# A change to a kernel

A Trainium2 kernel in raw Bass. Each change is traced through the code before it is run; then its result is given, and at the end why.

## The inputs

The reference program's inputs, by name, type and shape:

~~~text
x: float32 [2048, 128]
adj: float32 [2048, 2048]
L0_gnn_W_proj: float32 [128, 128]
L0_gnn_b_proj: float32 [128]
L0_gnn_W_gcn: float32 [128, 128]
L0_gnn_b_gcn: float32 [128]
L0_ffn_Wg: float32 [128, 8]
L0_ffn_bg: float32 [8]
L0_ffn_bias: float32 [8]
L0_ffn_W1: float32 [8, 128, 256]
L0_ffn_b1: float32 [8, 256]
L0_ffn_W2: float32 [8, 256, 128]
L0_ffn_b2: float32 [8, 128]
L1_gnn_w: float32 [128, 128]
L1_ffn_ln1_w: float32 [128]
L1_ffn_ln2_w: float32 [128]
L1_ffn_wq: float32 [128, 128]
L1_ffn_wk: float32 [64, 128]
L1_ffn_wv: float32 [64, 128]
L1_ffn_wo: float32 [128, 128]
L1_ffn_router_w: float32 [8, 128]
L1_ffn_w1: float32 [8, 341, 128]
L1_ffn_w2: float32 [8, 128, 341]
L1_ffn_w3: float32 [8, 341, 128]
~~~

## The kernel

This version passes the check below. Parts that the changes do not touch are left out, as marked.

~~~python
from contextlib import ExitStack
import concourse.bass as bass
from concourse import mybir
F32 = mybir.dt.float32
F16 = mybir.dt.float16
BF16 = mybir.dt.bfloat16
I32 = mybir.dt.int32
ALU = mybir.AluOpType
ACT = mybir.ActivationFunctionType
AX_X = mybir.AxisListType.X
P = 128
T = 2048
D = 128
NT = T // P
CW = 512
NC = T // CW
TPC = CW // P
# ... lines 18 to 26 left out
H1 = 341
KS1 = [(0, 128), (128, 128), (256, 85)]
NH = 4
NKV = 2
HD = 32
SX = 32.0
SW = 256.0
SH = 8.0
SQ = 8.0
STAGE = 99
class Chain:
    def __init__(self, eng, sem):
        self.eng, self.sem, self.done, self.here = eng, sem, 0, 0
# ... lines 40 to 55 left out
def program(nc, x_in, adj_t, adj_in, w_proj, b_proj, w_gcn, b_gcn, f0_wg, f0_bg, f0_bias, f0_w1, f0_b1,
            f0_w2, f0_b2, g1_w, ln1, ln2, wq, wk, wv, wo, w_router, f1_w1, f1_w2, f1_w3, cos_t, sin_t, out):
    with ExitStack() as ctx:
        def sb(name, shape, dt=F32):
            return ctx.enter_context(nc.sbuf_tensor(name, shape, dt))
        def sem(name):
            return ctx.enter_context(nc.semaphore(name))
        A = sb("A", [P, NT, T])
        x = sb("x", [P, NT, D])
        xn = sb("xn", [P, NT, D])
        G = sb("G", [P, NT, D])
        R = sb("R", [P, 5 * T])
        xT = sb("xT", [P, T])
        ident = sb("ident", [P, P])
        ones = sb("ones", [P, 32])
        ones_b = sb("ones_b", [P, 32], BF16)
        neg_half = sb("neg_half", [P, NT])
        rev = sb("rev", [P, NT, 8])
        wmat = sb("wmat", [P, 3, P])
# ... lines 75 to 80 left out
        mv = sb("mv", [P, NT, 2])
        ve = sb("ve", [P, NT])
        rstd = sb("rstd", [P, NT])
        rd = sb("rd", [P, NT])
        dis = sb("dis", [P, NT])
# ... lines 86 to 89 left out
        factor = sb("factor", [P, 4])
# ... lines 91 to 117 left out
        G16 = G[:, :, :].rearrange("p t d -> p (t d)").bitcast(F16)
        xh, xl = G16[:, 0:T], G16[:, T:2 * T]
        assert o <= 5 * T
# ... lines 121 to 126 stand in the diff
        wq32, wk32, wv32, wo32, wr32 = (R[:, o + a:o + b] for a, b in ((0, 128), (128, 192), (192, 256), (256, 384), (384, 392)))
        o += 392
# ... lines 129 to 187 stand in the diff
        ps = ctx.enter_context(nc.psum_tensor("ps", [P, 8, CW], F32))
        s_x = [sem(f"x_chunk{g}_loaded") for g in range(NC)]
# ... lines 190 to 193 left out
        s_cpool = sem("pool_steps")
        s_dve = sem("vector_steps")
        s_acts = sem("scalar_steps")
        s_var = sem("variance_ready")
        s_rstd = sem("rstd_ready")
# ... lines 199 to 253 left out
        s_agg1 = sem("gnn1_aggregated")
        s_hagg = sem("gnn1_aggregate_copied")
        s_z = sem("gnn1_product")
        s_zn = sem("gnn1_negative_part")
        s_ez = sem("gnn1_exp_ready")
        s_x3 = sem("gnn1_added")
        s_attw = sem("attention_weights_loaded")
        s_attws = sem("attention_weights_split")
        s_hn = sem("attention_rows_ready")
        s_qp = sem("query_product")
        s_kp = sem("key_product")
        s_vp = sem("value_product")
        s_qr = sem("query_rotated")
        s_kr = sem("key_rotated")
        s_qhi = sem("query_high_ready")
        s_khi = sem("key_high_ready")
        s_V = sem("values_ready")
# ... lines 271 to 277 stand in the diff
        s_st = sem("scores_ready")
        s_p = sem("probabilities_ready")
        s_pv = sem("probabilities_used")
        s_od = sem("attention_sums_copied")
        s_yT = sem("attention_output_ready")
# ... lines 283 to 286 left out
        s_tr1 = sem("layer1_rows_transposed")
        s_thi = sem("layer1_high_ready")
        s_tlo = sem("layer1_low_ready")
# ... lines 290 to 295 left out
        s_tail = sem("expert1_tail_rows_cleared")
# ... lines 297 to 300 left out
        s_ghi = sem("hidden1_high")
# ... lines 302 to 309 left out
        def max_units(c):
            return [("max", t, h, b) for t in range(TPC * c, TPC * c + TPC) for h in range(NH) for b in range(c + 1)]
        def neg_units(c):
            return [("neg", c, h) for h in range(NH)]
        def filled_by_pe(what):
            return what[0] in ("max", "neg", "out", "tr", "logit")
        after = {2: ("out",), 3: ("rows",), 4: ("tr",), 6: ("logit",)}
# ... lines 317 to 319 left out
        for what in max_units(0) + neg_units(0):
# ... lines 321 to 339 left out
        TAIL_BANK = 7
        EARLY, LATE = slice(0, NT - TPC), slice(NT - TPC, NT)
# ... lines 342 to 347 stand in the diff
        small = [
            (wmat[:, 2, :], g1_w), (cols[:, 1:2], b_gcn), (cols[:, 2:3], ln1), (cols[:, 3:4], ln2),
# ... lines 350 to 372 left out
        def _(sp):
# ... lines 374 to 398 left out
            if STAGE >= 3:
                sp.wait_ge(s_add0, E0 * NC + 2)
                for dst, src in ((cos_sb, cos_t), (sin_sb, sin_t)):
                    for h in range(NH):
                        sp.dma_start(dst[HD * h:HD * h + HD, :], src).then_inc(s_attw, 16)
                for dst, src in ((wq32, wq), (wk32, wk), (wv32, wv), (wo32, wo), (wr32, w_router)):
                    sp.dma_start(dst, src).then_inc(s_attw, 16)
            def load_expert1(s, e):
                sp.dma_start(v13[:, s, 0, :], f1_w1[bass.ds(e, 1), :, :].rearrange("a p h -> (a p) h")).then_inc(s_ld1[s], 16)
                sp.dma_start(v13[:, s, 1, :], f1_w3[bass.ds(e, 1), :, :].rearrange("a p h -> (a p) h")).then_inc(s_ld1[s], 16)
                sp.dma_start(v2[:, s, 0:2, :], f1_w2[bass.ds(e, 1), 0:2 * P, :].rearrange("a (k p) d -> (a p) k d", p=P)
                             ).then_inc(s_ld1[s], 16)
# ... lines 411 to 427 stand in the diff
                        load_expert1(s, 2 * i + s)
                for g in range(NC):
                    sp.wait_ge(s_add1, (E1 - 1) * NC + g + 1 + 2)
                    sp.dma_start(out[:, TPC * g:TPC * g + TPC, :], x[:, TPC * g:TPC * g + TPC, :]).then_inc(s_out, 16)
                sp.wait_ge(s_out, 16 * NC)
            else:
                if STAGE == 1:
                    sp.wait_ge(s_x1, NC)
                elif STAGE == 2:
                    sp.wait_ge(s_add0, E0 * NC + 2)
# ... lines 438 to 442 left out
        def _(pool):
# ... lines 444 to 462 left out
            for j in range(1, NT):
                pool.wait_ge(s_A[j], 16)
                pool.tensor_tensor(asum, A[:, 0, :] if j == 1 else asum, A[:, j, :], ALU.add).then_inc(s_asum, 1)
                pool.wait_ge(s_asum, j)
            if STAGE >= 2:
                for g in range(NC):
                    inverse_root(NC + g + 1, g)
# ... lines 470 to 476 stand in the diff
                times(st_w1[:, s], st_w1[:, s], 0)
                chain(times(flat0(st_w2, s), flat0(st_w2, s), 0))
# ... lines 479 to 483 left out
                pool.tensor_tensor(w1l[:, s], st_w1[:, s], w1h[:, s], ALU.subtract).then_inc(s_w1s, 1)
                chain(times(flat0(w2h, s), flat0(st_w2, s), 1))
                pool.tensor_tensor(w2l[:, s], st_w2[:, s], w2h[:, s], ALU.subtract).then_inc(s_w2, 1)
# ... lines 487 to 494 left out
            pool.tensor_tensor(dis[:, :], sm[:, 11, :], neg_half[:, :], ALU.pow).then_inc(s_dis, 1)
# ... lines 496 to 510 stand in the diff
                                     pattern=[[-1, P]], channel_multiplier=1))
# ... lines 512 to 520 stand in the diff
                chain(pool.tensor_tensor(rstd[:, w], ve[:, w], neg_half[:, 0:TPC], ALU.pow))
                chain(pool.tensor_tensor(rd[:, w], rstd[:, w], rstd[:, w], ALU.mult))
                chain(pool.tensor_tensor(rd[:, w], rd[:, w], mv[:, w, 1], ALU.mult))
# ... lines 524 to 538 stand in the diff
            split_expert1(0, 1, None)
            split_expert1(1, 1, None)
            for g in range(NC):
                w = slice(TPC * g, TPC * g + TPC)
                pool.wait_ge(s_ms, g + 1)
                pool.tensor_tensor(rd[:, w], ve[:, w], neg_half[:, 0:TPC], ALU.pow).then_inc(s_r2, 1)
# ... lines 545 to 551 left out
        def _(act):
# ... lines 553 to 588 left out
            def relu(i, gg, k):
# ... lines 590 to 593 left out
                act.activation(h32[:, u % 4, :], ps[:, H_BANKS[u % 4], :], ACT.Relu, bias=b1[:, s, k:k + 1],
                               scale=1.0 / (SX * SW))
                act.activation(hh_hi[:, gg % 4, k, :], ps[:, H_BANKS[u % 4], :], ACT.Relu, bias=b1s[:, s, k:k + 1],
                               scale=SH / (SX * SW)).then_inc(s_relu, 1)
# ... lines 598 to 615 left out
            if STAGE < 3:
                return
            def aggregate_copy(c):
# ... lines 619 to 650 stand in the diff
            def router_exp(n, w):
                act.wait_ge(s_route, n * ROUTE_STEPS + 2)
                act.activation(lg1[:, 2, w], lg1[:, 1, w], ACT.Exp).then_inc(s_re, 1)
            for n, (c, j) in enumerate(steps):
                t0 = max(0, P * (j - TPC * c))
                for pair in range(2):
# ... lines 657 to 659 left out
                    act.activation(Pb[:, n % 2, 2 * pair:2 * pair + 2, t0:CW], ps[:, 2 * pair:2 * pair + 2, t0:CW], ACT.Exp,
                                   scale=1.0 / (SQ * SQ * float(HD) ** 0.5)).then_inc(s_p, 1)
# ... lines 662 to 666 left out
                if last_step(c, j):
                    act.wait_ge(s_pv, n + 1)
                    act.activation(o_sb, ps[:, 6, :], ACT.Copy)
                    act.activation(d_sb, ps[:, 7, :], ACT.Copy).then_inc(s_od, 1)
            act.sem_inc(s_silu, 3)
            def silu(i, u):
# ... lines 673 to 676 left out
                act.activation(silu_sb[0:r, k, :], ps[0:r, k, :], ACT.Silu, scale=1.0 / (SX * SW)).then_inc(s_silu, 1)
            def high_hidden(i, u):
                gg, k = u // 3, u % 3
# ... lines 680 to 686 stand in the diff
                high_hidden(0, u - 1)
# ... lines 688 to 697 left out
        def _(pe):
# ... lines 699 to 843 left out
            if STAGE < 3:
                return
# ... lines 846 to 919 stand in the diff
                    pe.wait_ge(s_m, c + 1)
                    for q in range(TPC):
                        last = pe.matmul(ps[KQ:KQ + 1, bank, P * q:P * q + P], m16[:, h, q:q + 1], ident_h[:, :],
                                         start=True, stop=True)
                elif what[0] == "out":
# ... lines 925 to 932 stand in the diff
                    for q in range(TPC):
                        last = pe.transpose(ps[:, bank, P * q:P * q + P], G[:, TPC * c + q, :], ident[:, :])
                else:
                    c = what[1]
                    pe.wait_ge(s_rmf, unit_no[("tr", c)] + 1)
                    for q in range(TPC):
                        t = TPC * c + q
                        for m, (a, b) in enumerate(((th, 0), (tl, 0), (th, 1))):
                            last = pe.matmul(ps[:, bank, 8 * q:8 * q + 8], a[:, P * t:P * t + P], watt[:, b, WR:WR + 8],
                                             start=(m == 0), stop=(m == 2))
                last.then_inc(s_rm, 1)
            def scores(n, h):
# ... lines 945 to 947 left out
                t0 = max(0, P * k)
                if first_step(c, j):
                    pe.wait_ge(s_rmf, unit_no[("neg", c, NH - 1)] + 1)
                if n and h % 2 == 0:
                    pe.wait_ge(s_p, 2 * (n - 1) + pair + 1)
# ... lines 953 to 960 stand in the diff
                c, j = steps[n]
                t0 = max(0, P * (j - TPC * c))
                pe.wait_ge(s_p, 2 * n + 2)
                if first_step(c, j) and c:
# ... lines 965 to 980 stand in the diff
                todo = [what for what in units_at[step] if filled_by_pe(what)]
                ends = last_step(*step) and n + 1 < len(steps)
                parts = [4, 5, 6, 7, 0, 1, 2, 3] if ends else list(range(8))
                among = 4 if ends else 8
                done = 0
                for turn, part in enumerate(parts):
# ... lines 987 to 989 left out
                    done = upto
# ... lines 991 to 995 left out
            def hidden1(i, gg):
# ... lines 997 to 999 left out
                for k, (k0, r) in enumerate(KS1):
                    u = 3 * gg + k
                    for m, (free, ready) in enumerate(((s_silu, s_h1), (s_hh, s_h3))):
# ... lines 1003 to 1006 left out
                        last.then_inc(ready, 1)
            def output1(i, gg):
# ... lines 1009 to 1013 left out
                for q in range(TPC):
# ... lines 1015 to 1021 stand in the diff
            pe.wait_ge(s_rmf, unit_no[("logit", NC - 2)] + 1)
            hidden1(0, 0)
            unit(("out", NC - 1))
# ... lines 1025 to 1029 left out
            pe.wait_ge(s_rmf, unit_no[("logit", NC - 1)] + 1)
# ... lines 1031 to 1040 left out
        def _(dve):
# ... lines 1042 to 1044 left out
            def statistics(g, src):
                for t in range(TPC * g, TPC * g + TPC):
                    last = dve.bn_stats(bst[:, t, :], src[:, t, :])
                chain(last)
                for t in range(TPC * g, TPC * g + TPC):
                    last = dve.bn_aggr(mv[:, t, :], bst[:, t, :])
                chain(last)
                dve.tensor_scalar(ve[:, TPC * g:TPC * g + TPC], mv[:, TPC * g:TPC * g + TPC, 1], EPS_LN, None,
                                  ALU.add).then_inc(s_var, 1)
            def normalise(n, g, src, dst):
                dve.wait_ge(s_rstd, n)
                for t in range(TPC * g, TPC * g + TPC):
                    last = dve.tensor_scalar(dst[:, t, :], src[:, t, :], mv[:, t, 0:1], rstd[:, t:t + 1], ALU.subtract, ALU.mult)
                last.then_inc(s_xn, 1)
# ... lines 1059 to 1237 left out
            if STAGE >= 4:
                dve.wait_ge(s_attw, 16 * (2 * NH + 5))
# ... lines 1240 to 1242 left out
                for part in range(2):
                    for a, b, n in ((WQ, WQR, NH), (WK, WKR, NKV)):
                        w = HD * n
                        src = watt[:, part, a:a + w].rearrange("p (h s d) -> p h s d", h=n, s=2)
                        dst = watt[:, part, b:b + w].rearrange("p (h s d) -> p h s d", h=n, s=2)
# ... lines 1248 to 1301 stand in the diff
                at = n * ROUTE_STEPS + step
                logits, exps, eq, key = lg1[:, 0, w], lg1[:, 2, w], lg1[:, 1, w], lg1[:, 8, w]
# ... lines 1304 to 1309 left out
                if step == 0:
                    dve.wait_ge(s_rmf, unit_no[("logit", (w.stop - 1) // TPC)] + 1)
# ... lines 1312 to 1344 left out
            def unit(what):
                if filled_by_pe(what):
                    n, bank = unit_no[what], unit_bank(what)
                    dve.wait_ge(s_rm, n + 1)
                if what[0] == "max":
                    _, t, h, b = what
                    width = P * (t % TPC + 1) if b == t // TPC else CW
                    dve.reduce_max(pm[:, h, t % TPC, b:b + 1], ps[:, bank, 0:width], AX_X).then_inc(s_rmf, 1)
                    c = t // TPC
                    if what == max_units(c)[-1]:
                        dve.wait_ge(s_rmf, n + 1)
                        chain(dve.reduce_max(m32[:, :, :], pm[:, :, :, 0:c + 1], AX_X))
                        dve.tensor_scalar(m16[:, :, :], m32[:, :, :], -1.0 / 16.0, None, ALU.mult).then_inc(s_m, 1)
# ... lines 1358 to 1364 stand in the diff
                    dve.tensor_tensor(rows(xn, c), ps[:, bank, :], rows(xn, c), ALU.add).then_inc(s_rmf, 1)
                    dve.wait_ge(s_rmf, n + 1)
# ... lines 1367 to 1373 left out
                    dve.scalar_tensor_tensor(out=ve[:, w], in0=ve[:, w], scalar=EPS_RMS, in1=mv[:, w, 1], op0=ALU.add,
                                             op1=ALU.add).then_inc(s_ms, 1)
# ... lines 1376 to 1397 left out
            def normalised(c, part):
                w = slice(P * part, P * part + P)
                if part < TPC:
                    if part == 0:
                        dve.wait_ge(s_od, c + 1)
# ... lines 1403 to 1412 stand in the diff
                    while part <= TPC and what[0] == "out":
                        normalised(c - 1, part)
                        part += 1
# ... lines 1416 to 1419 left out
                if last_step(c, j):
                    part = 0
# ... lines 1422 to 1426 left out
            def hidden(i, u):
# ... lines 1428 to 1432 left out
                dve.scalar_tensor_tensor(out=g32[0:r, u % 6, :], in0=ps[0:r, 3 + k, :], scalar=SH / (SX * SW),
                                         in1=silu_sb[0:r, k, :], op0=ALU.mult, op1=ALU.mult).then_inc(s_hh, 1)
            def low_hidden(i, u):
# ... lines 1436 to 1442 stand in the diff
                if isinstance(i, int) and 8 * i + gg == 0:
                    weight_column(0, 0, EARLY)
# ... lines 1445 to 1516 left out
~~~

## The check

Each version is built for the chip and then run in the instruction-level simulator with its race detector on. The run must end, and the outputs must be finite and agree with the reference within bounds. A version can fail by a data race, a semaphore race, a deadlock, NaN or inf, wrong values, a read of memory that it has not written, or a refusal by the build. The simulator fills memory that was never written with NaN and refuses most reads of bytes that still belong to an earlier tile. The race detector takes semaphore waits and drains, with what follows from them, as order. Queue order serves between TensorE's matmuls and transposes, except in the row-tile case below; on another engine it does not order a compute instruction's write after an earlier compute instruction's read, whatever the distance. It also counts as data races, when nothing orders them, two engines on one PSUM bank and 32-partition quadrant, reads included; two matmuls from different row tiles of one tiling mode into one bank and quadrant; and two Pool instructions in which different Q7 cores both read or both write the same 16 partitions, the cores being counted from each operand's start partition. A wait on an engine's compute instruction covers its earlier compute instructions. Most reads of SBUF or PSUM bytes last written under another tensor's name are refused, padding included.

## Change 1, to the kernel above

~~~diff
--- before.py
+++ after.py
@@ -121,6 +121,7 @@
         hagg = R[:, 0:2 * CW].rearrange("p (b t) -> p b t", b=2)
         zs = R[:, 2 * CW:4 * CW].rearrange("p (b t) -> p b t", b=2)
         ez = R[:, 4 * CW:6 * CW].rearrange("p (b t) -> p b t", b=2)
+        frow = R[:, 6 * CW:8 * CW].rearrange("p (b t) -> p b t", b=2)
         cos_sb = R[:, 2 * T:3 * T]
         sin_sb = R[:, 3 * T:4 * T]
         o = 4 * T
@@ -129,59 +130,51 @@
         watt = R[:, o:o + 456].bitcast(F16).rearrange("p (s n) -> p s n", s=2)
         WQ, WQR, WK, WKR, WV, WR = 0, 128, 256, 320, 384, 448
         o += 456
-        AF = A[:, :, :].rearrange("p j t -> p (j t)")
+        A16 = A[:, :, :].bitcast(F16)
         KQ = 3 * HD
-        Qs = AF[:, 0:NH * T // 2].bitcast(F16).rearrange("p (h t) -> p h t", h=NH)
-        a = NH * T // 2
-        Ks = AF[:, a:a + NKV * T // 2].bitcast(F16).rearrange("p (h t) -> p h t", h=NKV)
-        a += NKV * T // 2
-        Pb = AF[:, a:a + 2 * NH * CW].rearrange("p (b h t) -> p b h t", b=2, h=NH)
-        a += 2 * NH * CW
-        V = AF[:, a:a + NT * NKV * HD].rearrange("p (t d) -> p t d", t=NT)
-        a += NT * NKV * HD
-        yT = AF[:, a:a + T]
-        a += T
-        q16 = AF[:, a:a + T].bitcast(F16).rearrange("p (s t) -> p s t", s=2)
-        a += T
-        k16 = AF[0:NKV * HD, a:a + T].bitcast(F16).rearrange("p (s t) -> p s t", s=2)
-        a += T
-        rope = AF[:, a:a + 6 * CW].rearrange("p (n t) -> p n t", n=6)
-        a += 6 * CW
-        o_sb = AF[:, a:a + CW]
-        d_sb = AF[:, a + CW:a + 2 * CW]
-        r_sb = AF[:, a + 2 * CW:a + 3 * CW]
-        a += 3 * CW
-        pm = AF[:, a:a + NH * TPC * NC].rearrange("p (h q b) -> p h q b", h=NH, q=TPC)
-        a += NH * TPC * NC
-        m32 = AF[:, a:a + 16].rearrange("p (h q) -> p h q", h=NH)
-        m16 = AF[:, a + 16:a + 24].bitcast(F16).rearrange("p (h q) -> p h q", h=NH)
-        a += 24
-        ident_b = AF[:, a:a + 64].bitcast(BF16)
-        ident_h = AF[:, a + 64:a + 128].bitcast(F16)
-        mask_ts = AF[:, a + 128:a + 192].bitcast(BF16)
-        mask_st = AF[:, a + 192:a + 256].bitcast(BF16)
-        a += 256
-        v13 = AF[:, a:a + 4 * H1].rearrange("p (s m h) -> p s m h", s=2, m=2)
-        a += 4 * H1
-        v2 = AF[:, a:a + 2 * 3 * D].rearrange("p (s k d) -> p s k d", s=2, k=3)
-        a += 6 * D
-        v13h = AF[:, a:a + 2 * H1].bitcast(F16).rearrange("p (s m h) -> p s m h", s=2, m=2)
-        a += 2 * H1
-        v13l = AF[:, a:a + 2 * H1].bitcast(F16).rearrange("p (s m h) -> p s m h", s=2, m=2)
-        a += 2 * H1
-        v2h = AF[:, a:a + 3 * D].bitcast(F16).rearrange("p (s k d) -> p s k d", s=2, k=3)
-        a += 3 * D
-        v2l = AF[:, a:a + 3 * D].bitcast(F16).rearrange("p (s k d) -> p s k d", s=2, k=3)
-        a += 3 * D
-        assert a <= NT * T
-        a = 0
-        silu_sb = AF[:, a:a + 3 * CW].rearrange("p (b t) -> p b t", b=3)
-        a += 3 * CW
-        g32 = AF[:, a:a + 6 * CW].rearrange("p (b t) -> p b t", b=6)
-        a += 6 * CW
-        g_hi = AF[:, a:a + 6 * CW].bitcast(F16).rearrange("p (b k t) -> p b k t", b=4, k=3)
-        a += 6 * CW
-        g_lo = AF[:, a:a + 6 * CW].bitcast(F16).rearrange("p (b k t) -> p b k t", b=4, k=3)
+        def slot(c, j, n=1):
+            return A[:, j:j + n, CW * c:CW * c + CW]
+        def half(c, j, k):
+            return A16[:, j, 2 * CW * c + CW * k:2 * CW * c + CW * k + CW]
+        def queries(c, h):
+            return half(c, h // 2, h % 2)
+        def keys(c, kv):
+            return half(c, 2, kv)
+        def values(t, kv):
+            o = CW * (t // TPC) + NKV * HD * (t % TPC) + HD * kv
+            return A[:, 3, o:o + HD]
+        def q16(c, part):
+            return half(c, 4, part)
+        def k16(c, part):
+            return half(c, 5, part)[0:NKV * HD]
+        rope = slot(0, 6, 6)
+        yT = slot(1, 6, 4)
+        o_sb, d_sb, r_sb = (A[:, j, CW:2 * CW] for j in (10, 11, 12))
+        Pb = slot(3, 6, 8).rearrange("p (b h) t -> p b h t", b=2)
+        o = 3 * CW
+        pm = A[:, 15, o:o + NH * TPC * NC].rearrange("p (h q b) -> p h q b", h=NH, q=TPC)
+        o += NH * TPC * NC
+        m32 = A[:, 15, o:o + 16].rearrange("p (h q) -> p h q", h=NH)
+        m16 = A[:, 15, o + 16:o + 24].bitcast(F16).rearrange("p (h q) -> p h q", h=NH)
+        o = 4 * T + 848
+        ident_b = R[:, o:o + 64].bitcast(BF16)
+        ident_h = R[:, o + 64:o + 128].bitcast(F16)
+        mask_ts = R[:, o + 128:o + 192].bitcast(BF16)
+        mask_st = R[:, o + 192:o + 256].bitcast(BF16)
+        v13 = A[:, 6:10, 2 * CW:2 * CW + H1].rearrange("p (s m) h -> p s m h", s=2)
+        v2 = A[:, 10:12, 2 * CW:2 * CW + 3 * D].rearrange("p s (k d) -> p s k d", k=3)
+        v13h = A16[:, 12:16, 4 * CW:4 * CW + H1].rearrange("p (s m) h -> p s m h", s=2)
+        v13l = A16[:, 12:16, 5 * CW:5 * CW + H1].rearrange("p (s m) h -> p s m h", s=2)
+        v2h = A16[:, 12:14, 0:3 * D].rearrange("p s (k d) -> p s k d", k=3)
+        v2l = A16[:, 12:14, CW:CW + 3 * D].rearrange("p s (k d) -> p s k d", k=3)
+        silu_sb = slot(0, 6, 3)
+        g32 = slot(0, 0, 6)
+        def g_hi(b, k):
+            n = 3 * b + k
+            return half(3, 6 + n // 2, n % 2)
+        def g_lo(b, k):
+            n = 3 * b + k
+            return half(3, n // 2, n % 2)
         xT16 = xT[:, :].bitcast(F16)
         lg1 = R[:, 2 * T:2 * T + 10 * NT * 8].rearrange("p (n t e) -> p n t e", n=10, e=8)
         th, tl = xT16[:, 0:T], xT16[:, T:2 * T]
@@ -271,7 +264,7 @@
         s_qlo = sem("query_low_ready")
         s_klo = sem("key_low_ready")
         s_mc = sem("masks_made")
-        s_stack = [sem(f"queries_keys_stacked_half{i}") for i in range(2)]
+        s_stack = [sem(f"queries_keys_stacked_chunk{i}") for i in range(NC)]
         s_rm = sem("row_max_bank_filled")
         s_rmf = sem("row_max_bank_read")
         s_m = sem("row_max_ready")
@@ -342,6 +335,7 @@
         def unit_bank(what):
             return TAIL_BANK if what[0] in ("out", "tr", "logit") and what[1] == NC - 1 else 4 + unit_no[what] % 2
         H_BANKS = (0, 1, 6, 7)
+        EARLY_UNITS = 8
         ROUTE_STEPS = 23
         block = ctx.enter_context(nc.Block())
         first = [(wmat[:, 0, :], w_proj), (wmat[:, 1, :], w_gcn), (cols[:, 0:1], b_proj)]
@@ -411,17 +405,16 @@
                 sp.dma_start(v2[0:KS1[2][1], s, 2, :], f1_w2[bass.ds(e, 1), 2 * P:H1, :].rearrange("a p d -> (a p) d")
                              ).then_inc(s_ld1[s], 16)
             if STAGE >= 4:
+                for c in range(NC):
+                    for done, src, dst, heads, order in ((s_qlo, q16, queries, NH, (0, 1, 0)), (s_klo, k16, keys, NKV, (0, 0, 1))):
+                        sp.wait_ge(done, c + 1)
+                        for n, part in enumerate(order):
+                            for h in range(heads):
+                                sp.dma_start(dst(c, h)[HD * n:HD * n + HD], src(c, part)[HD * h:HD * h + HD]
+                                             ).then_inc(s_stack[c], 16)
                 sp.wait_ge(s_tail, 1)
                 load_expert1(0, 0)
                 load_expert1(1, 1)
-                for half in range(2):
-                    w = slice(2 * CW * half, 2 * CW * half + 2 * CW)
-                    for done, src, dst, heads, order in ((s_qlo, q16, Qs, NH, (0, 1, 0)), (s_klo, k16, Ks, NKV, (0, 0, 1))):
-                        sp.wait_ge(done, 2 * half + 2)
-                        for n, part in enumerate(order):
-                            for h in range(heads):
-                                sp.dma_start(dst[HD * n:HD * n + HD, h, w], src[HD * h:HD * h + HD, part, w]
-                                             ).then_inc(s_stack[half], 16)
                 with sp.Fori(1, E1 // 2) as i:
                     for s in range(2):
                         sp.wait_ge(s_w22, 2 * i + s)
@@ -470,7 +463,10 @@
             if STAGE < 2:
                 return
             def times(out, v, n):
-                return pool.tensor_tensor(out, v, factor[:, n:n + 1].broadcast_to([P, v.shape[1]]), ALU.mult)
+                f = factor[:, n:n + 1]
+                if len(v.shape) == 3:
+                    f = f.unsqueeze(2)
+                return pool.tensor_tensor(out, v, f.broadcast_to(list(v.shape)), ALU.mult)
             flat0 = lambda v, s: v[:, s].rearrange("p k d -> p (k d)")
             def split_expert0(s, count, free):
                 pool.wait_ge(s_ld0[s], 48 * count)
@@ -496,15 +492,6 @@
             if STAGE < 3:
                 return
             pool.wait_ge(s_dis, 1)
-            for g in range(NC):
-                w = slice(TPC * g, TPC * g + TPC)
-                pool.wait_ge(s_var, 2 * NC + g + 1)
-                chain(pool.tensor_tensor(rstd[:, w], ve[:, w], neg_half[:, 0:TPC], ALU.pow))
-                pool.tensor_tensor(rd[:, w], rstd[:, w], dis[:, w], ALU.mult).then_inc(s_rstd, 1)
-            if STAGE < 4:
-                return
-            pool.wait_ge(s_agg1, NC)
-            pool.memset(v2[:, :, 2, :], 0.0).then_inc(s_tail, 1)
             chain(pool.memset(mask_ts[:, :], 0.0))
             chain(pool.memset(mask_st[:, :], 0.0))
             chain(pool.affine_select(out=mask_ts[:, :], in_=mask_ts[:, :], compare_op=ALU.is_ge, fill=NEG, base=0,
@@ -512,9 +499,15 @@
             chain(pool.affine_select(out=mask_st[:, :], in_=mask_st[:, :], compare_op=ALU.is_ge, fill=NEG, base=0,
                                      pattern=[[1, P]], channel_multiplier=-1))
             chain(pool.tensor_copy(ident_b[:, :], ident[:, :]))
-            chain(pool.tensor_copy(ident_h[:, :], ident[:, :]))
-            pool.memset(Ks[KQ:KQ + 1, :, :], 16.0).then_inc(s_mc, 1)
+            pool.tensor_copy(ident_h[:, :], ident[:, :]).then_inc(s_mc, 1)
             pool.wait_ge(s_mc, 1)
+            for g in range(NC):
+                w = slice(TPC * g, TPC * g + TPC)
+                pool.wait_ge(s_var, 2 * NC + g + 1)
+                chain(pool.tensor_tensor(rstd[:, w], ve[:, w], neg_half[:, 0:TPC], ALU.pow))
+                pool.tensor_tensor(rd[:, w], rstd[:, w], dis[:, w], ALU.mult).then_inc(s_rstd, 1)
+            if STAGE < 4:
+                return
             for g in range(NC):
                 w = slice(TPC * g, TPC * g + TPC)
                 pool.wait_ge(s_var, 3 * NC + g + 1)
@@ -524,15 +517,20 @@
                 chain(pool.tensor_scalar(rd[:, w], rd[:, w], EPS_RMS, None, ALU.add))
                 chain(pool.tensor_tensor(rd[:, w], rd[:, w], neg_half[:, 0:TPC], ALU.pow))
                 pool.tensor_tensor(rd[:, w], rd[:, w], rstd[:, w], ALU.mult).then_inc(s_rstd, 1)
-            flat13 = lambda v, s: v[:, s].rearrange("p m h -> p (m h)")
+                pool.wait_ge(s_rstd, 3 * NC + g + 1)
+                for kv in range(NKV):
+                    last = pool.memset(keys(g, kv)[KQ:KQ + 1], 16.0)
+                last.then_inc(s_mc, 1)
+                pool.wait_ge(s_mc, g + 2)
+            pool.memset(v2[:, :, 2, :], 0.0).then_inc(s_tail, 1)
             chain(pool.tensor_scalar(factor[:, 3:4], cols[:, 3:4], SW, None, ALU.mult))
             def split_expert1(s, count, free):
                 pool.wait_ge(s_ld1[s], 64 * count)
-                times(flat13(v13, s), flat13(v13, s), 3)
+                times(v13[:, s], v13[:, s], 3)
                 chain(times(flat0(v2, s), flat0(v2, s), 0))
                 if free is not None:
                     pool.wait_ge(s_y1, free)
-                chain(times(flat13(v13h, s), flat13(v13, s), 1))
+                chain(times(v13h[:, s], v13[:, s], 1))
                 pool.tensor_tensor(v13l[:, s], v13[:, s], v13h[:, s], ALU.subtract).then_inc(s_w13, 1)
                 chain(times(flat0(v2h, s), flat0(v2, s), 1))
                 pool.tensor_tensor(v2l[:, s], v2[:, s], v2h[:, s], ALU.subtract).then_inc(s_w22, 1)
@@ -619,32 +617,40 @@
                 act.wait_ge(s_agg1, c + 1)
                 if c >= 2:
                     act.wait_ge(s_z, c - 1)
-                act.activation(hagg[:, c % 2, :], ps[:, c, :], ACT.Copy).then_inc(s_hagg, 1)
+                act.activation(hagg[:, c % 2, :], ps[:, c % 2, :], ACT.Copy).then_inc(s_hagg, 1)
             def elu_exp(c):
                 act.wait_ge(s_zn, c + 1)
                 act.activation(ez[:, c % 2, :], ez[:, c % 2, :], ACT.Exp).then_inc(s_ez, 1)
-            aggregate_copy(0)
-            for c in range(1, NC):
-                aggregate_copy(c)
-                elu_exp(c - 1)
-            elu_exp(NC - 1)
+            def high1(c):
+                act.wait_ge(s_tr1, c + 1)
+                act.activation(th[:, CW * c:CW * c + CW], ps[:, 3, :], ACT.Copy, scale=SX).then_inc(s_thi, 1)
+            def high_queries(c):
+                act.wait_ge(s_qr, c + 1)
+                act.activation(q16(c, 0), rope[:, 2, :], ACT.Copy).then_inc(s_qhi, 1)
+            def values_and_high_keys(c):
+                act.wait_ge(s_vp, c + 1)
+                act.activation(A[:, 3, CW * c:CW * c + TPC * NKV * HD], ps[:, 3, 0:TPC * NKV * HD],
+                               ACT.Copy, scale=1.0 / (SX * SW)).then_inc(s_V, 1)
+                act.wait_ge(s_kr, c + 1)
+                act.activation(k16(c, 0), rope[0:NKV * HD, 5, :], ACT.Copy).then_inc(s_khi, 1)
+            if STAGE < 4:
+                for c in range(NC):
+                    aggregate_copy(c)
+                    elu_exp(c)
             if STAGE < 4:
                 return
-            def high1(n, bank):
-                g = n % NC
-                act.wait_ge(s_tr1, n + 1)
-                act.activation(th[:, CW * g:CW * g + CW], ps[:, bank, :], ACT.Copy, scale=SX).then_inc(s_thi, 1)
-            for g in range(NC):
-                high1(g, 6 + g % 2)
-            for g in range(NC):
-                w = slice(CW * g, CW * g + CW)
-                act.wait_ge(s_qr, g + 1)
-                act.activation(q16[:, 0, w], rope[:, 2, :], ACT.Copy).then_inc(s_qhi, 1)
-                act.wait_ge(s_vp, g + 1)
-                act.activation(V[:, TPC * g:TPC * g + TPC, :].rearrange("p t d -> p (t d)"), ps[:, 4 + g % 2, 0:TPC * NKV * HD],
-                               ACT.Copy, scale=1.0 / (SX * SW)).then_inc(s_V, 1)
-                act.wait_ge(s_kr, g + 1)
-                act.activation(k16[:, 0, w], rope[0:NKV * HD, 5, :], ACT.Copy).then_inc(s_khi, 1)
+            aggregate_copy(0)
+            for c in range(1, NC + 1):
+                if c >= 2:
+                    high_queries(c - 2)
+                elu_exp(c - 1)
+                if c >= 2:
+                    values_and_high_keys(c - 2)
+                high1(c - 1)
+                if c < NC:
+                    aggregate_copy(c)
+            high_queries(NC - 1)
+            values_and_high_keys(NC - 1)
             def high_of_rows(c):
                 act.wait_ge(s_rm, unit_no[("tr", c)] + 1)
                 act.activation(th[:, CW * c:CW * c + CW], ps[:, unit_bank(("tr", c)), :], ACT.Copy, scale=SX).then_inc(s_thi, 1)
@@ -680,7 +686,7 @@
                 r = KS1[k][1]
                 act.wait_ge(s_hh, 24 * i + u + 1 + 3)
                 act.wait_ge(s_y1, 8 * i + gg + 1)
-                act.activation(g_hi[0:r, gg % 4, k, :], g32[0:r, u % 6, :], ACT.Copy).then_inc(s_ghi, 1)
+                act.activation(g_hi(gg % 4, k)[0:r], g32[0:r, u % 6, :], ACT.Copy).then_inc(s_ghi, 1)
             silu(0, 0)
             for u in range(1, 24):
                 silu(0, u)
@@ -846,74 +852,82 @@
             def aggregate(c):
                 if c == 0:
                     pe.wait_ge(s_xn, 3 * NC)
+                if c >= 2:
+                    pe.wait_ge(s_hagg, c - 1)
                 for j in range(NT):
+                    if STAGE >= 4:
+                        if c >= 2 and j == 0:
+                            query_products(c - 2)
+                        if c >= 2 and j == 4:
+                            key_value_products(c - 2)
+                        if c >= 1 and j == 13:
+                            transposed_rows(c - 1)
+                    if c >= 1 and j == 2:
+                        times_w(c - 1)
                     if j // TPC == c:
                         q = j % TPC
-                        pe.matmul(ps[:, c, P * q:P * q + P], G[:, j, :], ident[:, :], start=(j == 0), stop=False,
+                        pe.matmul(ps[:, c % 2, P * q:P * q + P], G[:, j, :], ident[:, :], start=(j == 0), stop=False,
                                   skip_group_check=True)
-                    last = pe.matmul(ps[:, c, :], G[:, j, :], A[:, j, CW * c:CW * c + CW],
+                    last = pe.matmul(ps[:, c % 2, :], G[:, j, :], A[:, j, CW * c:CW * c + CW],
                                      start=(j == 0 and c > 0), stop=(j == NT - 1), skip_group_check=True)
                 last.then_inc(s_agg1, 1)
             def times_w(c):
                 pe.wait_ge(s_hagg, c + 1)
-                if c >= 2:
-                    pe.wait_ge(s_x3, c - 1)
+                if c:
+                    pe.wait_ge(s_x3, c)
                 for q in range(TPC):
-                    last = pe.matmul(ps[:, 4 + c % 2, P * q:P * q + P], hagg[:, c % 2, P * q:P * q + P], wmat[:, 2, :],
+                    last = pe.matmul(ps[:, 2, P * q:P * q + P], hagg[:, c % 2, P * q:P * q + P], wmat[:, 2, :],
                                      start=True, stop=True)
                 last.then_inc(s_z, 1)
-            aggregate(0)
-            for c in range(1, NC):
-                aggregate(c)
-                times_w(c - 1)
-            times_w(NC - 1)
-            if STAGE < 4:
-                return
-            for g in range(NC):
-                pe.wait_ge(s_hn, g + 1)
-                if g >= 2:
-                    pe.wait_ge(s_tlo, g - 1)
+            def transposed_rows(c):
+                pe.wait_ge(s_hn, c + 1)
+                if c:
+                    pe.wait_ge(s_V, c)
                 for q in range(TPC):
-                    last = pe.transpose(ps[:, 6 + g % 2, P * q:P * q + P], G[:, TPC * g + q, :], ident[:, :])
+                    last = pe.transpose(ps[:, 3, P * q:P * q + P], frow[:, c % 2, P * q:P * q + P], ident[:, :])
                 last.then_inc(s_tr1, 1)
             def product3(dst, w0, w1, g):
                 for n, (b, a) in enumerate(((0, th), (0, tl), (1, th))):
                     last = pe.matmul(dst, watt[:, b, w0:w1], a[:, CW * g:CW * g + CW], start=(n == 0), stop=(n == 2))
                 return last
-            pe.wait_ge(s_attws, 1)
-            for g in range(NC):
-                pe.wait_ge(s_tlo, g + 1)
-                if g:
-                    pe.wait_ge(s_qr, g)
-                product3(ps[:, 0, :], WQ, WQR, g)
-                product3(ps[:, 1, :], WQR, WK, g).then_inc(s_qp, 1)
-                if g:
-                    pe.wait_ge(s_kr, g)
-                product3(ps[0:NKV * HD, 2, :], WK, WKR, g)
-                product3(ps[0:NKV * HD, 3, :], WKR, WV, g).then_inc(s_kp, 1)
-                if g >= 2:
-                    pe.wait_ge(s_V, g - 1)
+            def query_products(c):
+                if c == 0:
+                    pe.wait_ge(s_attws, 1)
+                else:
+                    pe.wait_ge(s_kr, c)
+                pe.wait_ge(s_tlo, c + 1)
+                product3(ps[:, 6, :], WQ, WQR, c)
+                product3(ps[:, 7, :], WQR, WK, c).then_inc(s_qp, 1)
+            def key_value_products(c):
                 for q in range(TPC):
-                    t = TPC * g + q
+                    t = TPC * c + q
                     for n, (a, b) in enumerate(((th, 0), (tl, 0), (th, 1))):
-                        last = pe.matmul(ps[:, 4 + g % 2, NKV * HD * q:NKV * HD * (q + 1)], a[:, P * t:P * t + P],
+                        last = pe.matmul(ps[:, 3, NKV * HD * q:NKV * HD * (q + 1)], a[:, P * t:P * t + P],
                                          watt[:, b, WV:WR], start=(n == 0), stop=(n == 2))
                 last.then_inc(s_vp, 1)
+                pe.wait_ge(s_qr, c + 1)
+                product3(ps[0:NKV * HD, 6, :], WK, WKR, c)
+                product3(ps[0:NKV * HD, 7, :], WKR, WV, c).then_inc(s_kp, 1)
+            for c in range(NC):
+                aggregate(c)
+            if STAGE < 4:
+                times_w(NC - 1)
+                return
             def unit(what):
                 n, bank = unit_no[what], unit_bank(what)
                 if n >= 2:
                     pe.wait_ge(s_rmf, n if bank == TAIL_BANK else n - 1)
                 if what[0] == "max":
                     _, t, h, b = what
-                    if (t, h, b) == (2 * TPC, 0, 0):
-                        pe.wait_ge(s_stack[1], 16 * 3 * (NH + NKV))
+                    if (t % TPC, h, b) == (0, 0, 0):
+                        pe.wait_ge(s_stack[t // TPC], 16 * 3 * (NH + NKV))
                     diagonal = b == t // TPC
                     width = P * (t % TPC + 1) if diagonal else CW
                     if diagonal:
                         pe.matmul(ps[:, bank, width - P:width], ident_b[:, :], mask_ts[:, :], start=True, stop=False,
                                   skip_group_check=True)
-                    last = pe.matmul(ps[:, bank, 0:width], Qs[0:KQ, h, P * t:P * t + P],
-                                     Ks[0:KQ, h // (NH // NKV), CW * b:CW * b + width], start=not diagonal, stop=True,
+                    last = pe.matmul(ps[:, bank, 0:width], queries(t // TPC, h)[0:KQ, P * (t % TPC):P * (t % TPC) + P],
+                                     keys(b, h // (NH // NKV))[0:KQ, 0:width], start=not diagonal, stop=True,
                                      skip_group_check=True)
                 elif what[0] == "neg":
                     _, c, h = what
@@ -925,8 +939,7 @@
                     c = what[1]
                     pe.wait_ge(s_yT, c + 1)
                     for q in range(TPC):
-                        t = TPC * c + q
-                        last = pe.matmul(ps[:, bank, P * q:P * q + P], yT[:, P * t:P * t + P], wo32, start=True, stop=True)
+                        last = pe.matmul(ps[:, bank, P * q:P * q + P], yT[:, c, P * q:P * q + P], wo32, start=True, stop=True)
                 elif what[0] == "tr":
                     c = what[1]
                     pe.wait_ge(s_fn, c + 1)
@@ -953,8 +966,8 @@
                 if k >= 0:
                     pe.matmul(ps[:, h, t0:t0 + P], ident_b[:, :], mask_st[:, :], start=True, stop=False,
                               skip_group_check=True)
-                last = pe.matmul(ps[:, h, t0:CW], Ks[0:KQ + 1, h // (NH // NKV), P * j:P * j + P],
-                                 Qs[0:KQ + 1, h, CW * c + t0:CW * c + CW], start=k < 0, stop=True, skip_group_check=True)
+                last = pe.matmul(ps[:, h, t0:CW], keys(j // TPC, h // (NH // NKV))[0:KQ + 1, P * (j % TPC):P * (j % TPC) + P],
+                                 queries(c, h)[0:KQ + 1, t0:CW], start=k < 0, stop=True, skip_group_check=True)
                 if h % 2:
                     last.then_inc(s_st, 1)
             def weigh(n, bank, heads):
@@ -965,16 +978,26 @@
                     pe.wait_ge(s_od, c)
                 for h in heads:
                     kv = h // (NH // NKV)
-                    w = V[:, j, HD * kv:HD * kv + HD] if bank == 6 else ones[:, :]
+                    w = values(j, kv) if bank == 6 else ones[:, :]
                     last = pe.matmul(ps[HD * h:HD * h + HD, bank, t0:CW], w, Pb[:, n % 2, h, t0:CW],
                                      start=first_step(c, j), stop=last_step(c, j), skip_group_check=True)
                 if bank == 7 and h == NH - 1:
                     last.then_inc(s_pv, 1)
+            pe.wait_ge(s_mc, 1)
+            early = max_units(0) + neg_units(0)
+            query_products(NC - 2)
+            times_w(NC - 1)
+            for what in early[0:EARLY_UNITS]:
+                unit(what)
+            key_value_products(NC - 2)
+            transposed_rows(NC - 1)
+            for what in early[EARLY_UNITS:]:
+                unit(what)
+            query_products(NC - 1)
+            key_value_products(NC - 1)
+            pe.wait_ge(s_kr, NC)
             pe.wait_ge(s_V, NC)
-            pe.wait_ge(s_stack[0], 16 * 3 * (NH + NKV))
-            pe.wait_ge(s_mc, 1)
-            for what in max_units(0) + neg_units(0):
-                unit(what)
+            pe.wait_ge(s_mc, NC + 1)
             for h in range(NH):
                 scores(0, h)
             for n, step in enumerate(steps):
@@ -1015,7 +1038,7 @@
                     n = 0
                     for k, (_, r) in enumerate(KS1):
                         for a, w in ((g_hi, v2h), (g_hi, v2l), (g_lo, v2h)):
-                            last = pe.matmul(ps[:, 6 + gg % 2, P * q:P * q + P], a[0:r, gg % 4, k, P * q:P * q + P],
+                            last = pe.matmul(ps[:, 6 + gg % 2, P * q:P * q + P], a(gg % 4, k)[0:r, P * q:P * q + P],
                                              w[0:r, s, k, :], start=(n == 0), stop=(n == 8))
                             n += 1
                 last.then_inc(s_y1, 1)
@@ -1248,54 +1271,64 @@
                         dve.tensor_scalar(dst[:, :, 0, :], src[:, :, 1, :], -1.0, None, ALU.mult)
                         last = dve.tensor_copy(dst[:, :, 1, :], src[:, :, 0, :])
                 last.then_inc(s_attws, 1)
-            for c in range(NC):
+            def elu(c):
                 dve.wait_ge(s_z, c + 1)
-                if c >= 2:
-                    dve.wait_ge(s_x3, c - 1)
                 for q in range(TPC):
                     t = TPC * c + q
-                    last = dve.tensor_scalar(zs[:, c % 2, P * q:P * q + P], ps[:, 4 + c % 2, P * q:P * q + P], dis[:, t:t + 1],
+                    last = dve.tensor_scalar(zs[:, c % 2, P * q:P * q + P], ps[:, 2, P * q:P * q + P], dis[:, t:t + 1],
                                              None, ALU.mult)
                 chain(last)
-                if c >= 2:
-                    dve.wait_ge(s_ez, c - 1)
                 dve.tensor_scalar(ez[:, c % 2, :], zs[:, c % 2, :], 0.0, None, ALU.min).then_inc(s_zn, 1)
                 chain(dve.scalar_tensor_tensor(out=rows(x, c), in0=zs[:, c % 2, :], scalar=0.0, in1=rows(x, c), op0=ALU.max, op1=ALU.add))
                 dve.wait_ge(s_ez, c + 1)
                 dve.scalar_tensor_tensor(out=rows(x, c), in0=ez[:, c % 2, :], scalar=-1.0, in1=rows(x, c), op0=ALU.add,
                                          op1=ALU.add).then_inc(s_x3, 1)
-                if STAGE >= 4:
-                    dve.wait_ge(s_x3, c + 1)
-                    statistics(c, x)
+            if STAGE < 4:
+                for c in range(NC):
+                    elu(c)
             if STAGE < 4:
                 return
-            for g in range(NC):
-                normalise(3 * NC + g + 1, g, x, xn)
-                for t in range(TPC * g, TPC * g + TPC):
-                    last = dve.tensor_scalar(G[:, t, :], x[:, t, :], mv[:, t, 0:1], rd[:, t:t + 1], ALU.subtract, ALU.mult)
+            def elu_and_statistics(c):
+                elu(c)
+                dve.wait_ge(s_x3, c + 1)
+                statistics(c, x)
+            def layer1_rows(c):
+                normalise(3 * NC + c + 1, c, x, xn)
+                if c >= 2:
+                    dve.wait_ge(s_tr1, c - 1)
+                for q in range(TPC):
+                    t = TPC * c + q
+                    last = dve.tensor_scalar(frow[:, c % 2, P * q:P * q + P], x[:, t, :], mv[:, t, 0:1], rd[:, t:t + 1],
+                                             ALU.subtract, ALU.mult)
                 last.then_inc(s_hn, 1)
-            def low1(n, bank):
-                g = n % NC
-                dve.wait_ge(s_thi, n + 1)
-                dve.scalar_tensor_tensor(out=tl[:, CW * g:CW * g + CW], in0=ps[:, bank, :], scalar=SX,
-                                         in1=th[:, CW * g:CW * g + CW], op0=ALU.mult, op1=ALU.subtract).then_inc(s_tlo, 1)
-            for g in range(NC):
-                low1(g, 6 + g % 2)
-            for g in range(NC):
-                w = slice(CW * g, CW * g + CW)
-                for (bank, parts, b0, ready, done, hi_done, lo_done, dst) in (
-                        (0, P, 0, s_qp, s_qr, s_qhi, s_qlo, q16), (2, NKV * HD, 3, s_kp, s_kr, s_khi, s_klo, k16)):
-                    dve.wait_ge(ready, g + 1)
-                    for n, table in enumerate((cos_sb, sin_sb)):
-                        last = dve.scalar_tensor_tensor(out=rope[0:parts, b0 + n, :], in0=ps[0:parts, bank + n, :],
-                                                        scalar=SQ / (SX * SW), in1=table[0:parts, w], op0=ALU.mult, op1=ALU.mult)
-                    chain(last)
-                    dve.tensor_tensor(rope[0:parts, b0 + 2, :], rope[0:parts, b0, :], rope[0:parts, b0 + 1, :],
-                                      ALU.add).then_inc(done, 1)
-                for (parts, b0, hi_done, lo_done, dst) in ((P, 0, s_qhi, s_qlo, q16), (NKV * HD, 3, s_khi, s_klo, k16)):
-                    dve.wait_ge(hi_done, g + 1)
-                    dve.tensor_tensor(dst[:, 1, w], rope[0:parts, b0 + 2, :], dst[:, 0, w], ALU.subtract).then_inc(lo_done, 1)
-                dve.wait_ge(s_klo, g + 1)
+            def low1(c):
+                dve.wait_ge(s_thi, c + 1)
+                dve.scalar_tensor_tensor(out=tl[:, CW * c:CW * c + CW], in0=ps[:, 3, :], scalar=SX,
+                                         in1=th[:, CW * c:CW * c + CW], op0=ALU.mult, op1=ALU.subtract).then_inc(s_tlo, 1)
+            def rotate(c, parts, b0, ready, done, high_done, low_done, dst):
+                dve.wait_ge(ready, c + 1)
+                for n, table in enumerate((cos_sb, sin_sb)):
+                    last = dve.scalar_tensor_tensor(out=rope[0:parts, b0 + n, :], in0=ps[0:parts, 6 + n, :],
+                                                    scalar=SQ / (SX * SW), in1=table[0:parts, CW * c:CW * c + CW],
+                                                    op0=ALU.mult, op1=ALU.mult)
+                chain(last)
+                dve.tensor_tensor(rope[0:parts, b0 + 2, :], rope[0:parts, b0, :], rope[0:parts, b0 + 1, :],
+                                  ALU.add).then_inc(done, 1)
+                dve.wait_ge(high_done, c + 1)
+                dve.tensor_tensor(dst(c, 1), rope[0:parts, b0 + 2, :], dst(c, 0), ALU.subtract).then_inc(low_done, 1)
+                dve.wait_ge(low_done, c + 1)
+            def rotate_queries(c):
+                rotate(c, P, 0, s_qp, s_qr, s_qhi, s_qlo, q16)
+            def rotate_keys(c):
+                rotate(c, NKV * HD, 3, s_kp, s_kr, s_khi, s_klo, k16)
+            for c in range(NC - 1):
+                if c:
+                    rotate_queries(c - 1)
+                elu_and_statistics(c)
+                if c:
+                    rotate_keys(c - 1)
+                layer1_rows(c)
+                low1(c)
             def route(step, w, n):
                 W = w.stop - w.start
                 bc = lambda v: v.unsqueeze(2).broadcast_to([P, W, 8])
@@ -1358,7 +1391,7 @@
                         dve.wait_ge(s_m, c + 1)
                 elif what[0] == "neg":
                     _, c, h = what
-                    dve.tensor_copy(Qs[KQ:KQ + 1, h, CW * c:CW * c + CW], ps[KQ:KQ + 1, bank, :]).then_inc(s_rmf, 1)
+                    dve.tensor_copy(queries(c, h)[KQ:KQ + 1], ps[KQ:KQ + 1, bank, :]).then_inc(s_rmf, 1)
                 elif what[0] == "out":
                     c = what[1]
                     w = slice(TPC * c, TPC * c + TPC)
@@ -1403,10 +1436,20 @@
                     dve.reciprocal(r_sb[:, w], d_sb[:, w]).then_inc(s_rec, 1)
                 else:
                     dve.wait_ge(s_rec, TPC * (c + 1))
-                    dve.tensor_tensor(yT[:, CW * c:CW * c + CW], o_sb, r_sb, ALU.mult).then_inc(s_yT, 1)
+                    dve.tensor_tensor(yT[:, c, :], o_sb, r_sb, ALU.mult).then_inc(s_yT, 1)
                     dve.wait_ge(s_yT, c + 1)
-            for what in max_units(0) + neg_units(0):
+            early = max_units(0) + neg_units(0)
+            rotate_queries(NC - 2)
+            elu_and_statistics(NC - 1)
+            for what in early[0:EARLY_UNITS]:
                 unit(what)
+            rotate_keys(NC - 2)
+            layer1_rows(NC - 1)
+            low1(NC - 1)
+            for what in early[EARLY_UNITS:]:
+                unit(what)
+            rotate_queries(NC - 1)
+            rotate_keys(NC - 1)
             part = TPC + 1
             for n, (c, j) in enumerate(steps):
                 for what in units_at[(c, j)]:
@@ -1436,7 +1479,7 @@
                 gg, k = u // 3, u % 3
                 r = KS1[k][1]
                 dve.wait_ge(s_ghi, 24 * i + u + 1)
-                dve.tensor_tensor(g_lo[0:r, gg % 4, k, :], g32[0:r, u % 6, :], g_hi[0:r, gg % 4, k, :],
+                dve.tensor_tensor(g_lo(gg % 4, k)[0:r], g32[0:r, u % 6, :], g_hi(gg % 4, k)[0:r],
                                   ALU.subtract).then_inc(s_glo, 1)
             def add1(i, gg):
                 s, g = gg // NC % 2, gg % NC
~~~

### Trace

1. Hunks in order.
- `frow` added in `R[:, 6*CW:8*CW]`.
- The views of `A` are re-laid per column chunk (`slot`, `half`); `ident_b`, `ident_h` and the masks move to `R`.
- `s_stack` becomes one semaphore per chunk; `EARLY_UNITS = 8`.
- SP: stacking DMAs per chunk, placed before `load_expert1`.
- Pool: `times` takes 3-D operands; masks are made earlier; the wait `s_agg1 >= NC` is removed; key-row memsets go per chunk; the `v2` memset moves.
- ACT, PE, DVE: aggregation interleaved with layer-1 work; banks `c % 2`, 2, 3, 6, 7.
- PE and DVE tails: the early units are mixed with chunks 2 and 3.

2. Layout in `R`. `o = 4*T + 848` equals 392 + 456 past `4*T`, so the masks end at 8192 + 1104 = 9296 ≤ 10240. `frow` ends at 4096, where `cos_sb` starts. No overlap there.

3. Layout in `A`. Chunk 0 holds queries in rows 0-1, keys 2, values 3, `q16` 4, `k16` 5, `rope` 6-11, `v2h`/`v2l` 12-13. Chunk 1 holds `yT` 6-9 and `o_sb`, `d_sb`, `r_sb` 10-12. Chunk 2 holds `v13` 6-9, `v2` 10-11, `v13h`/`v13l` 12-15. Chunk 3 holds `Pb` 6-13, `pm`, `m32`, `m16` in row 15. All fp16 offsets are even and each view is disjoint while live. `flat0(v2, s)` still merges (k step 128, d 128).

4. Is chunk c of `A` overwritten only after `aggregate(c)` has read it? `rope` is written after `s_qp >= 1`, a PE instruction issued in `aggregate(2)`, later than `aggregate(0)`. `q16(c)` follows `s_qr >= c+1`, likewise. Pool's key memset for g follows `s_var >= 3*NC+g+1`, from `statistics(g)`, from `s_z >= g+1`, from `s_hagg`, from `s_agg1 >= g+1`. The `v2` memset follows g = 3, so the removed `s_agg1` wait is covered. `pm` (chunk 3) is written after `s_rm`, raised by PE after `aggregate(3)`. Closed by those chains.

5. PE order. agg0; agg1 {j2 `times_w(0)`, j13 `transposed_rows(0)`}; agg2 {`s_hagg>=1`, j0 QP0, j2 W1, j4 KV0, j13 TR1}; agg3 {`s_hagg>=2`, QP1, W2, KV1, TR2}; then QP2, W3, units 0-7, KV2, TR3, units 8-19, QP3, KV3.
DVE order: elu0, rows0, low0; rq0, elu1, rk0, rows1, low1; rq1, elu2, rk1, rows2, low2; rq2, elu3, units 0-7, rk2, rows3, low3, units 8-19, rq3, rk3.
ACT order: copy0; exp0, high0, copy1; hq0, exp1, vk0, high1, copy2; hq1, exp2, vk1, high2, copy3; hq2, exp3, vk2, high3; hq3, vk3.

6. Deadlock? W1 needs `s_hagg>=2`: copy1 follows high0, which needs TR0 (agg1, needs `s_hn>=1` from rows0). QP0 needs low0, which needs high0. KV0 waits `s_qr>=1` from rq0, which needs only QP0. rq0 then waits hq0; elu1 needs W1 and exp1; rk0 needs KV0 and vk0; TR1 needs rows1 and `s_V>=1`. The c = 3 trip repeats this. In the tail W3 needs copy3, after high2, after TR2 in agg3. Unit 0 waits `s_stack[0] >= 288`: 12 + 6 DMAs × 16 = 288, available after rk0. Units 0-7 ping-pong on `s_rm`/`s_rmf` after elu3. KV2, rk2, vk2, rows3, TR3, high3, low3 follow in matching order. `s_mc` reaches 1 + 4 = `NC + 1`. No cycle.

7. PSUM banks.
- Banks 0/1: `aggregate(c)` waits `s_hagg >= c-1`. `scores(0, h)` on banks 0-3 follows W3's `s_hagg>=4`, `s_V>=NC`, and `s_kr>=4`, which covers elu3's reads of bank 2.
- Bank 2: `times_w(c)` waits `s_x3 >= c`, a later DVE instruction than the reads.
- Bank 3: TR(c) waits `s_V >= c`; KV(c) follows QP(c)'s `s_tlo >= c+1`, which itself follows `s_thi`. ACT and DVE reads are serial by `s_thi`.
- Banks 6/7: QP waits `s_kr >= c`, the key products wait `s_qr >= c+1`, `weigh` follows `s_kr>=NC`.
- Banks 4/5 are used by units alone now.
- Interleaving touches no other bank's written-bits: the Trainium skill, "PSUM — Partial Sum Buffer", states that a first matmul clears only its own bank. For c = 0 the full matmul at j = 0 adds on columns 0-127 and overwrites the rest.

8. Removed DVE waits. `dve.wait_ge(s_x3, c - 1)` guarded `zs`; `elu_and_statistics` waits `s_x3 >= c+1` each trip, which covers it and `ez` reads. `s_ez >= c-1` is covered by the earlier `dve.wait_ge(s_ez, c + 1)`. `hagg` reuse: `act.wait_ge(s_z, c - 1)`. `frow` reuse: `dve.wait_ge(s_tr1, c - 1)`.

9. `rope` reuse. rq(c+1) writes `rope[:, 2]` after `s_qhi >= c+1` and `dve.wait_ge(low_done, c + 1)`; rows 0-1 and the key rows are closed the same way.

10. `xn` and `G`. Is `aggregate` still reading what DVE writes? PE reads `G`; DVE now writes `xn` and `frow`, not `G`. Later `G` writes ("rows" units) follow all aggregation through `s_yT` and `s_rm`; their lines are left out. `rstd`, `rd`, `mv` for chunk g: Pool rewrites the first two after `s_var >= 13+g`, and DVE's `statistics` rewrites `mv` before it raises that count; PE's `s_xn >= 12` precedes W0, so earlier readers are covered.

11. `frow` earlier users. Layer-0 views in `R` are left out; `hagg`, `zs`, `ez` sit beside it and `frow` is first written later than they are. The masks in `R` are written right after `s_dis >= 1`; which layer-0 views cover `R[9040:9296]` and whether `s_dis` follows them is left out.

12. Pool neighbours. The two memsets on partition 96 write disjoint halves of the same partition with no wait between them, both counted from the same start partition, so the same core serves both. Before them stands `pool.wait_ge(s_rstd, 3*NC+g+1)`, after them `pool.wait_ge(s_mc, g+2)`. The `v2` memset and the chained `tensor_scalar` both start at partition 0. In `split_expert1` all the `times` calls start at partition 0; the DMA into `v2[0:85, s, 2]` follows `s_tail`.

13. Semaphore races. `s_mc` is raised by Pool only, one increment in flight at a time. Each `s_stack[c]` is waited at its full 288. Stacking DMAs write rows 0-95 of `keys`; the memset writes row 96, disjoint partitions. PE reads row 96 only after `s_mc >= NC+1`; max units read `0:KQ`.

14. Late reuse. `g_hi` overlays `Pb` rows 6-11 of chunk 3, `g_lo` rows 0-5 of chunk 3, `g32` rows 0-5 of chunk 0, `silu_sb` overlays `rope`. `silu` follows ACT's `s_pv` wait for the last step; `hidden` and `high_hidden` follow from it, so PE's reads are covered. Stacking DMA reads of `q16(3)` are covered by the `s_stack[3]` wait at t = 12.

15. `th` reuse in `high_of_rows(c)` follows `s_rm`, raised after KV3. `high1(c)` overwrites `xT`; earlier readers are left out, and TR(c) comes after all earlier PE work. The new `f.unsqueeze(2).broadcast_to([P, 2, 341])` keeps dim 0 as partitions and is an SBUF operand.

16. Weighing. No printed line shows an unordered access, a cycle or a miscount. The riskiest new printed access is bank 3, shared by transposes and value products; it is closed by `pe.wait_ge(s_V, c)` and `pe.wait_ge(s_tlo, c + 1)`. The early mask writes into `R` depend on unprinted lines. The forecast is a pass.

Verdict before the run: it passes the check (chance of passing: 66 in 100).

### Result

The version passed the check.

## Why change 1 passed

A near version failed with a data race:

~~~text
RaceCondition: Serialization hazard (Pool instruction with Q7 core 6 writing SBUF partitions 96-111 then Pool instruction with Q7 core 0 writing SBUF partitions 96-111): the earlier instruction is Pool instruction #114 and engine Pool is only synchronized with Pool instructions through #113 when the current instruction issues; two Q7 cores both reading, or both writing, the same 16 SBUF partitions at the same time can corrupt data and hang the Pool engine (seen on trn2 hardware). Make the Pool engine wait for the earlier instruction's completion before it issues the current one.
Earlier instruction:
[cut]
~~~

From that version to this one:

~~~diff
--- before.py
+++ after.py
@@ -518,7 +518,9 @@
                 chain(pool.tensor_tensor(rd[:, w], rd[:, w], neg_half[:, 0:TPC], ALU.pow))
                 pool.tensor_tensor(rd[:, w], rd[:, w], rstd[:, w], ALU.mult).then_inc(s_rstd, 1)
+                pool.wait_ge(s_rstd, 3 * NC + g + 1)
                 for kv in range(NKV):
                     last = pool.memset(keys(g, kv)[KQ:KQ + 1], 16.0)
                 last.then_inc(s_mc, 1)
+                pool.wait_ge(s_mc, g + 2)
             pool.memset(v2[:, :, 2, :], 0.0).then_inc(s_tail, 1)
             chain(pool.tensor_scalar(factor[:, 3:4], cols[:, 3:4], SW, None, ALU.mult))
~~~

The weakest place is the new per-chunk key-row memset on Pool. `pool.memset(keys(g, kv)[KQ:KQ + 1], 16.0)` starts at partition `KQ = 3 * HD` = 96. Its neighbours, `pool.tensor_tensor(rd[:, w], rd[:, w], rstd[:, w], ALU.mult)` before it and the next trip's `rstd` write or `pool.memset(v2[:, :, 2, :], 0.0)` after it, start at partition 0.

The rule comes from the message and the check: two Q7 cores may not both write the same 16 partitions unordered, cores being counted from the operand's start partition. A start-0 instruction writes partitions 96-111 with core 6; the memset writes there with core 0. Disjoint bytes do not help. The message's order, core 6 then core 0, fits the `rd` product followed by a key-row memset. The message names no line, only #114 and #113, but these memsets are the only printed Pool writes that start at partition 96, and the `rd` product is the start-0 write just before them, with no wait on it in the failing version.

`pool.wait_ge(s_rstd, 3 * NC + g + 1)` (13 to 16) closes that pair. `pool.wait_ge(s_mc, g + 2)` (2 to 5) closes the reverse pair; no version lacking only that wait is shown. The Trainium skill, "GPSIMD Engine Reference", states that consecutive Pool instructions are no barrier between cores.

The old kernel also had start-0 neighbours around its partition-96 memset: `chain(pool.tensor_copy(ident_h[:, :], ident[:, :]))` likely ordered its `Ks` memset (`Chain`'s body is not printed), and `pool.wait_ge(s_mc, 1)` followed. The pass is the simulator's; the chip was not run.

The trace in hindsight. The forecast was right. Step 12 decided it by quoting both waits around the memsets, though it never named cores 6 and 0, and step 16 ranked bank 3 as riskiest instead. Step 7 overstates in "Banks 4/5 are used by units alone now": that holds for the phase the change touches, but `hidden` later reads `ps[0:r, 3 + k, :]`, banks 3 to 5. Steps 10, 11 and 15 rested on left-out lines (later `G` writes, layer-0 views under `R[9040:9296]` and `frow`, earlier `xT` readers); step 14 leaned on a partly unprinted `silu`. The pass settles these for the simulator only.

To carry over. When a change places a Pool instruction whose operand starts at a nonzero partition next to Pool instructions that start at partition 0, check for a wait on completion on both sides, even where the bytes are disjoint.
